# A change to a kernel

A Trainium2 kernel in raw Bass. Each change is traced through the code before it is run; then its result is given, and at the end why.

## The inputs

From the reference program:

~~~python
kernel_name = 'mk_conv_preact_d4_conv_nchw16_r2_52a106'
~~~

The reference program's inputs, by name, type and shape:

~~~text
x: float32 [8, 16, 64, 64]
L0_conv_W: float32 [4, 4, 48, 48, 3, 3]
L0_conv_b: float32 [4, 4, 48]
L1_conv_weight: float32 [16, 16, 3, 3]
L2_conv_base_weight: float32 [16, 16, 9, 9]
L2_conv_spline_weight: float32 [16, 16, 9, 9, 8]
L2_conv_spline_scaler: float32 [16, 16, 9, 9]
L2_conv_bias_weight: float32 [16]
L3_conv_combinator: float32 [16, 144]
L3_conv_bias: float32 [16]
~~~

## The kernel

This version passes the check below. Parts that the changes do not touch are left out, as marked.

~~~python
from contextlib import ExitStack
import numpy as np
import concourse.bass as bass
from concourse import mybir
P = 128
C = 16
WD = 64
HT = 64
PIX = 512
B = 8
K3 = 3
NG = 3
# ... lines 13 to 32 left out
HOFF = EVEN
SEG = 1 + EVEN + TS
# ... lines 35 to 40 left out
SLOTS_O = 4
# ... lines 42 to 54 left out
        self.rows = 6 * C if self.m == 3 else P
# ... lines 56 to 75 left out
ROW_AT = (0, EVEN, RW)
# ... lines 77 to 79 left out
def terms(kind, h, s):
    todo = []
    if kind == "33":
        own, rest = (-1, LEAD), (2 * LEAD - 1, 3 * LEAD)
        for dx in range(K3):
            at = shifted(own, s, dx)
            todo += [(0, at, P, dx * 96), (1, at, P, dx * 96), (0, at, P, 288 + dx * 96)]
# ... lines 87 to 94 left out
    if kind in ("22", "21", "31"):
        n = 2 if kind == "22" else 3
        for dy in range(n):
            for dx in range(2):
                at, tile = ROW_AT[h + dy] + dx, (n - 1 - dy) * 2 + 1 - dx
                todo += [(0, at, P, tile * P), (1, at, P, tile * P), (0, at, P, (2 * n + tile) * P)]
# ... lines 101 to 125 left out
def build(nc, x, l0w, l0b, l1w, l2base, l2spline, l2scale, l2bias, l3w, l3bias, consts, out):
# ... lines 127 to 155 left out
    TOTP, TOTCH = pieces_before[-1], chunks_before[-1]
# ... lines 157 to 161 left out
        user.update((q, s) for q in halves)
# ... lines 163 to 174 left out
    TURNS = ["cell0", "cell1"] + [TURN_STEPS[step] for step in sorted(TURN_STEPS)]
# ... lines 176 to 190 left out
    with ctx:
        def sb(name, shape, dt=F32):
            return ctx.enter_context(nc.sbuf_tensor(name, shape, dt))
        def sem(name):
            return ctx.enter_context(nc.semaphore(name))
        X = sb("X", [P, B, PIX])
        S = sb("S", [P, SLOTS_K * PIECE + SLOTS_S * SSLOT])
        F = sb("F", [P, SLOTS_F * 2 * PIECE], F32R)
        WA = sb("WA", [P, WA_SIZE], F32R)
        WX = sb("WX", [P, 8 * P + 1600], F32R)
        W3 = sb("W3", [P, 2, 4, P], F32R)
# ... lines 202 to 230 left out
        W1 = WX[:, 0:8 * P].rearrange("p (a t m) -> p a t m", a=2, m=P)
# ... lines 232 to 266 left out
        PB = [ctx.enter_context(nc.psum_tensor(f"PB{i}", [P, 512], F32)) for i in range(8)]
        OUT_BANK = PB[0:2]
        SPLINE_BANK = (PB[5], PB[6], PB[0])
        RING_BANK = PB[3:7]
        LAST_BANK = PB[3:5]
        BIAS_BANK = PB[0]
        STAT_BANK = (PB[7], PB[2])
        TR_BANK = PB[7]
# ... lines 275 to 291 left out
        wa_clear = sem("wa_clear")
# ... lines 293 to 300 left out
        w1_loaded, w2_loaded, w3_loaded = sem("w1_loaded"), sem("w2_loaded"), sem("w3_loaded")
        mv_ready = sem("mv_ready")
        group_ready = sem("group_ready")
# ... lines 304 to 307 left out
        dve_step = sem("dve_step")
# ... lines 309 to 312 left out
        evac_done = sem("evac_done")
# ... lines 314 to 335 left out
        def dma_total(dmas):
            return 16 * len(list(dmas))
# ... lines 338 to 425 left out
        def taps_view(name, part):
            rows, size, skip, n, step, first, run = taps_shape(name)
            every = WT[0:rows, part, 0:size].rearrange("p (n f) -> p n f", f=step)
            return every[:, skip:skip + n, first:first + run]
        def turned_view(name):
            rows, _, _, n, _, _, run = taps_shape(name)
            return TR_BANK[0:rows, 0:n * run].rearrange("p (n f) -> p n f", f=run)
# ... lines 433 to 460 left out
        def cell_spread(cell):
            def to(rows, at, n, t=None):
                dst = WA[rows, W_AT[cell.k] + at:W_AT[cell.k] + at + n].bitcast(F32)
# ... lines 464 to 466 left out
            if cell.m == 3:
# ... lines 468 to 471 left out
                at, g = (576, 2) if cell.n_in == 3 else (0, 0)
                for rows in (low, high):
                    yield to(rows, at, 288), taps[0, :, g]
                yield to(low, at + 288, 192), taps[1, :, g, :, 96:288]
                yield to(high, at + 288, 96), taps[1, :, g, :, 0:96]
# ... lines 477 to 502 left out
        def single_spread(to):
            for part in range(2):
                src = WT[0:C, part, 0:720].bitcast(F32).rearrange("p (x f) -> p x f", x=5)
                for s in range(2):
                    blocks = [(s * 4 * C + y * C, 0, 4 - y) for y in range(4)]
                    blocks += [(side * HALO + s * C, 2, (5, 0)[side]) for side in range(2)]
                    for row, tile, first in blocks:
                        dst = to[row:row + C, part, tile:tile + 2, :].bitcast(F32)
                        yield (dst.rearrange("p d (s f) -> p (d s) f", s=2),
                               src[:, s:s + 4, first * C:(first + 4) * C])
# ... lines 513 to 580 left out
        def _(sp):
# ... lines 582 to 598 left out
            def store_outputs(s):
                if s // B < NC - 1:
                    sp.wait_ge(evac_done, chunks_before[s + 1])
# ... lines 602 to 657 left out
        def _(pool):
# ... lines 659 to 674 left out
            def clear_taps(name):
                n = TURN_AT[name]
                before = TURNS[n - 2]
                if before in ("circular", "conv"):
                    loaded, to = (w1_loaded, W1) if before == "circular" else (w3_loaded, W3)
                    pool.wait_ge(loaded, dma_total(single_spread(to)))
# ... lines 681 to 693 left out
            def spread_single(name, b):
                to, loaded = (W1, w1_loaded) if name == "circular" else (W3, w3_loaded)
# ... lines 696 to 698 left out
                dmas = list(single_spread(to))
# ... lines 700 to 767 left out
            for s in range(STEPS):
# ... lines 769 to 797 left out
                for name, at in (("circular", 5 * B + 6), ("conv", 9 * B + 7)):
                    if at <= s < at + 3:
                        spread_single(name, s - at)
# ... lines 801 to 819 left out
                if k < NC - 1:
                    pool.wait_ge(evac_done, chunks_before[s + 1])
# ... lines 822 to 829 left out
            pool.wait_ge(out_done, TOTCH)
# ... lines 831 to 845 left out
            pool.wait_ge(w3_loaded, dma_total(single_spread(W3)))
# ... lines 847 to 872 left out
        def _(act):
# ... lines 874 to 900 left out
            def evacuate(s, chunks):
# ... lines 902 to 904 left out
                for c in chunks:
                    n = chunks_before[s] + c
                    at = 1 + (c // 2 * HOFF + c % 2 * (SEG + 1) if cell.m == 3 else c * HOFF)
                    act.wait_ge(out_done, n + 1)
                    act.activation(wide(to[:, at:at + TS])[:, :, 0:RX], pixels(RING_BANK[n % SLOTS_O][0:cell.rows, :]),
                                   ACT.Relu, bias=BIAS[0:cell.rows, k:k + 1]).then_inc(evac_done, 1)
# ... lines 911 to 967 left out
                act.wait_ge(k_ns, b + 1)
            def hats(n):
                b, g = divmod(n, KAN_SETS)
                if n >= 2:
                    act.wait_ge(near, n - 1)
                    act.wait_ge(far, n - 1)
                for j in range(GROUP):
                    t = g * GROUP + j % 2 * 2 + j // 2
                    last = act.activation(AA[n % 2][:, j * TS:(j + 1) * TS], NS[b % 2], ACT.Abs, scale=2.5,
                                          bias=CB[:, t:t + 1])
                last.then_inc(kan_u, 1)
                act.wait_ge(kan_u, n + 1)
                if n >= 2:
                    act.wait_ge(feat_ready, n - 1)
                if n == 0:
                    act.wait_ge(added[0], B)
                act.activation(A2[n % 2], AA[n % 2], ACT.Square, scale=3.0 ** 0.5).then_inc(kan_a2, 1)
                if n >= 2:
                    act.wait_ge(feat_lo, n - 1)
                act.activation(U2[n % 2], AA[n % 2], ACT.Square, scale=-1.0, bias=TWOS[:, 0:1]).then_inc(kan_v2, 1)
            def feature_hi(n):
                b, g = divmod(n, KAN_SETS)
                act.wait_ge(feat_ready, n + 1)
                if b:
                    act.wait_ge(tile_used, used(b - 1, f"group{g}"))
                    act.wait_ge(halo_rows[g], b * 8 * 16)
                elif g == 0:
                    act.wait_ge(out_done, TOTCH)
                else:
                    act.wait_ge(l1_done, B)
                act.activation(GROUP_TILES[g][:, :, :, 0], U2[n % 2].rearrange("p (o t f) -> p o t f", o=2, t=2),
                               ACT.Relu).then_inc(feat_hi, 1)
            def l3_rows(b):
                act.wait_ge(norm_ready, EVENT_AT[2, b])
                if b:
                    act.wait_ge(l3_lo, b)
                skewed(NS3, b).then_inc(l3_ns, 1)
                act.wait_ge(l3_ns, b + 1)
                if 0 < b <= B - 3:
                    act.wait_ge(l3_done, b)
                act.activation(l3_slot(b)[:, 0, 0], NS3, ACT.Copy).then_inc(l3_hi, 1)
            act.wait_ge(ns_clear, 1)
            act.wait_ge(lo_ready, TOTP)
            kan_image(0)
            hats(0)
            l1_rows(B - 1)
            for n in range(ROUNDS):
                b, g = divmod(n, KAN_SETS)
                if n:
                    feature_hi(n - 1)
                if g == 0:
                    if b:
                        act.wait_ge(silu_lo, b)
                    act.activation(SILU, NS[b % 2], ACT.Tanh, scale=0.5).then_inc(tanh_ready, 1)
                else:
                    act.wait_ge(silu_ready, b + 1)
                    if b:
                        act.wait_ge(tile_used, used(b - 1, "silu"))
                        act.wait_ge(halo_rows[KAN_SETS], b * 64)
                    act.activation(FR[:, 2, 0, 0], SILU, ACT.Copy).then_inc(silu_hi, 1)
                    if b + 1 < B:
                        kan_image(b + 1)
                if n + 1 < ROUNDS:
                    hats(n + 1)
                if g == 0 and b == 3:
                    act.wait_ge(edge_done, 2)
                if g == 0 and b >= 3:
                    l3_rows(b - 3)
            feature_hi(ROUNDS - 1)
            for b in range(B - 3, B):
                if b == B - 2:
                    act.wait_ge(l3_clear, 2)
                l3_rows(b)
        @block.vector
        def _(dve):
            steps = iter(range(1, 10000))
            nc.vector.memset(WT[:, :, :].bitcast(F32), 0.0).then_inc(wt_clear, 1)
            nc.vector.memset(XS[:, :, :], 0.0)
            gaps = flat[:, 2 * PIECE:4 * PIECE].rearrange("p (t f) -> p t f", t=4)
            nc.vector.memset(gaps[:, :, LEAD:HOFF], 0.0)
# ... lines 1048 to 1054 stand in the diff
                nc.vector.tensor_tensor(taps_view(name, 1), turned_view(name), taps_view(name, 0).bitcast(F32),
                                        ALU.subtract).then_inc(turned_lo, 1)
            dve.wait_ge(const_loaded, 6 * 16)
            for yi in range(YI):
                nc.vector.tensor_copy(BN_REP[:, yi], BN_IN[:, :])
                last = nc.vector.tensor_copy(OB_REP[:, yi], OB_IN[:, :])
            last.then_inc(bias_rep, 1)
            turned_lo_part("cell0")
            for i in range(HALF):
                dve.wait_ge(x_loaded[i], 4 * 16)
                dve.wait_ge(x_loaded_pool[i], 4 * 16)
                for s in range(2):
                    last = nc.vector.tensor_copy(X[s * 4 * C:(s + 1) * 4 * C, 2 * i].rearrange("p (y w) -> p y w", w=RX),
                                                 XROW[0:4 * C, i].rearrange("p y (w s) -> p s y w", s=2)[:, s])
                last.then_inc(x_split, 1)
            turned_lo_part("cell1")
            for b in range(B):
                if b % 2:
                    dve.wait_ge(x_split_act, b // 2 + 1)
                else:
                    dve.wait_ge(x_split, b // 2 + 1)
                last = nc.vector.bn_stats(STATS[:, b], X[:, b])
            last.then_inc(dve_step, 1)
            dve.wait_ge(dve_step, next(steps))
            for b in range(B):
                last = nc.vector.bn_aggr(MV[:, b], STATS[:, b])
            last.then_inc(dve_step, 1)
            dve.wait_ge(dve_step, next(steps))
            def squares(cols):
                m, v = MV[:, cols, 0], MV[:, cols, 1]
                nc.vector.tensor_tensor(NV[:, cols], m, m, ALU.mult).then_inc(dve_step, 1)
                dve.wait_ge(dve_step, next(steps))
                nc.vector.scalar_tensor_tensor(v, v, GN_EPS, NV[:, cols], ALU.add, ALU.add).then_inc(mv_ready, 1)
            def group_stats(cols, n):
                dve.wait_ge(group_ready, n)
                g = GM[:, cols, :].rearrange("p b a -> p (b a)")
                nc.vector.tensor_scalar(g, STAT_BANK[n % 2][:, 2 * cols.start:2 * cols.stop], -1.0, None, ALU.mult)\
                    .then_inc(dve_step, 1)
                dve.wait_ge(dve_step, next(steps))
                m, v = GM[:, cols, 0], GM[:, cols, 1]
                nc.vector.tensor_tensor(NV[:, cols], m, m, ALU.mult).then_inc(dve_step, 1)
                dve.wait_ge(dve_step, next(steps))
                nc.vector.scalar_tensor_tensor(VE[:, cols], NV[:, cols], -1.0, v, ALU.mult, ALU.subtract)\
                    .then_inc(nv_ready, 1)
            def image_stats(blk, b):
                par = EVENT_AT[blk, b] % B
                nc.vector.bn_stats(STATS[:, par], X[:, b]).then_inc(dve_step, 1)
                dve.wait_ge(dve_step, next(steps))
                nc.vector.bn_aggr(MV[:, par], STATS[:, par]).then_inc(dve_step, 1)
                dve.wait_ge(dve_step, next(steps))
                squares(slice(par, par + 1))
            def tail(blk, b):
                n = EVENT_AT[blk, b]
                if n > B:
                    dve.wait_ge(norm_ready, n - B)
                group_stats(slice(n % B, n % B + 1), n)
            squares(slice(0, B))
            group_stats(slice(0, B), 1)
            dve.wait_ge(bias_done, 1)
            bank = BIAS_BANK[:, 0:NG * C].rearrange("p (a r g) -> p a r g", a=4, r=4)
            bias = BIAS[:, :].rearrange("p (a r) -> p a r", a=4)
            for g in range(NG):
                rows = slice(32 * g, 32 * (g + 1))
                nc.vector.tensor_copy(bias[rows, 0:3, 1:3], bank[rows, 0:3, 1:3, g])
            for r, g in ((0, DOWN), (3, UP)):
                last = nc.vector.tensor_scalar(bias[:, 0:3, r], bank[:, 0:3, r, g], SIDE[:, 1:2], None, ALU.mult)
            last.then_inc(dve_step, 1)
            dve.wait_ge(dve_step, next(steps))
            for r in (0, 3):
                nc.vector.scalar_tensor_tensor(bias[:, 0:3, r], bank[:, 0:3, r, RIGHT], SIDE[:, 0:1], bias[:, 0:3, r],
                                               ALU.mult, ALU.add)
            nc.vector.tensor_copy(bias[:, 3, 0:3], bank[:, 3, 0:3, DOWN])
            nc.vector.tensor_copy(bias[:, 3, 3:4], bank[:, 3, 3:4, RIGHT])
            nc.vector.tensor_copy(OB[:, :], BIAS_BANK[:, 64:66]).then_inc(bias_ready, 1)
            u, w, f, cube = (EDGE[:, i, :] for i in range(4))
            nc.vector.scalar_tensor_tensor(f, CB[:, 0:BASES], -1.0, CB[:, 0:BASES], ALU.mult, ALU.max)\
                .then_inc(dve_step, 1)
            dve.wait_ge(dve_step, next(steps))
            nc.vector.tensor_scalar(u, f, 2.0, 2.0, ALU.min, ALU.subtract)
            nc.vector.tensor_scalar(w, f, 1.0, 1.0, ALU.min, ALU.subtract).then_inc(dve_step, 1)
# ... lines 1135 to 1188 left out
            for s in range(STEPS):
# ... lines 1190 to 1194 left out
                if k == NC - 1:
                    dve.wait_ge(evac_done, chunks_before[s + 1])
# ... lines 1197 to 1309 left out
        def _(pe):
            pe.wait_ge(const_loaded, 6 * 16)
            pe.wait_ge(wa_clear, 1)
# ... lines 1313 to 1320 left out
            def turn(name):
                n = TURN_AT[name]
                if n > 1:
                    pe.wait_ge(turned_lo, n - 1)
                view = turned_view(name)
                if name == "kan":
                    pe.wait_ge(kan_ready, 2)
                    for t in range(FEATS):
                        for dx in range(K3):
                            last = nc.tensor.matmul(view[:, order_at(t), (2 - dx) * C:(3 - dx) * C],
                                                    KAN[:, t * K3 + dx, :], REP, start=True, stop=True)
                elif name in ("circular", "conv"):
                    pe.wait_ge(single_loaded, 32)
                    raw = RAW_ONE[0][:, :].rearrange("o (c t) -> o t c", t=TAPS) if name == "circular" \
                        else RAW_ONE[1][:, :].rearrange("o (t c) -> o t c", t=TAPS)
                    for q in range(TAPS):
                        ky, kx = divmod(q, K3)
                        tap = TAPS - 1 - q if name == "circular" else q
                        last = nc.tensor.matmul(view[:, 2 - kx, (2 - ky) * C:(3 - ky) * C], raw[:, tap, :],
                                                IDF[0:C, 0:C], start=True, stop=True)
                else:
                    k = int(name[4:])
                    cell = cells[k]
                    pe.wait_ge(raw_loaded[k % 2], 16 * (k // 2 + 1))
                    raw = RAW[k % 2][:, :].rearrange("o (i t) -> o t i", t=TAPS)
                    groups = [g for g, _, _ in cell.outs]
                    step = groups[1] - groups[0] if cell.m > 1 else 1
                    pick = IDF[:, :].rearrange("o (g c) -> o g c", c=C)[:, groups[0]:groups[-1] + 1:step]
                    for q in range(TAPS):
                        ky, kx = divmod(q, K3)
                        if cell.m == 3:
                            to = view.rearrange("p (x o) f -> p x o f", o=3)[:, kx, :, (2 - ky) * C:(3 - ky) * C]
                        elif cell.m == 2:
                            to = view[:, 2 - kx, (2 - ky) * HALO:(3 - ky) * HALO]
                        else:
                            to = view[:, 2 - kx, (2 - ky) * C:(3 - ky) * C]
                        last = nc.tensor.matmul(to, raw[:, q, 0:cell.n_in * C], pick, start=True, stop=True)
                last.then_inc(turned, 1)
            PRODUCTS = ((0, 0), (0, 1), (1, 0))
            def products(bank, todo, open_, close):
                todo = [(weights[wp], moving[fp]) for weights, moving in todo for wp, fp in PRODUCTS]
                for n, (weights, moving) in enumerate(todo):
                    last = nc.tensor.matmul(pixels(bank[:, :]), weights, moving,
                                            start=open_ and n == 0, stop=close and n == len(todo) - 1)
                return last
            def at_shift(tile, rows, dx):
                return [wide(tile[0:rows, part])[:, :, dx:dx + RX] for part in range(2)]
            def cell_step(s):
                k, b = divmod(s, B)
                cell = cells[k]
                if b == 0:
                    pe.wait_ge(w_loaded[k % 2], w_after[k])
                per_piece = cell.chunks // cell.pieces
                for p in range(cell.pieces):
                    i = pieces_before[s] + p
                    pe.wait_ge(hi_ready, i + 1)
                    pe.wait_ge(lo_ready, i + 1)
                    for c in range(per_piece):
                        n = chunks_before[s] + p * per_piece + c
                        if n >= SLOTS_O:
                            pe.wait_ge(evac_done, n - SLOTS_O + 1)
                        bank = pixels(RING_BANK[n % SLOTS_O][0:cell.rows, :])
                        h, parity = (c, 0) if cell.m < 3 else divmod(c, 2)
                        todo = terms(cell.kind, h, parity)
                        for j, (part, at, rows, tile) in enumerate(todo):
                            first = W_AT[k] + tile
                            base = part * (PATCH if cell.kind == "21" else PIECE) + at
                            last = nc.tensor.matmul(bank, WA[0:rows, first:first + cell.rows],
                                                    wide(FZ[0:rows, i % SLOTS_F, base:base + TS])[:, :, 0:RX],
                                                    start=j == 0, stop=j == len(todo) - 1)
                        last.then_inc(out_done, 1)
            def single_step(bank, weights, own, halo):
                todo = [((weights[:, 0, 1 - dx], weights[:, 1, 1 - dx]), at_shift(own, P, dx)) for dx in range(2)]
                products(bank, todo, True, False)
                todo = [((weights[:, 0, 3 - dx], weights[:, 1, 3 - dx]), at_shift(halo, P, dx))
                        for dx in range(2)]
                return products(bank, todo, False, True)
            def l1_step(j):
                z = j % SLOTS_1
                pe.wait_ge(l1_lo, j + 1)
                pe.wait_ge(l1_halo[z], 8 * 16 * (j // SLOTS_1 + 1))
# ... lines 1402 to 1407 stand in the diff
                             start=True, stop=True)
            nc.tensor.matmul(BIAS_BANK[:, 64:66], OB_REP[:, :, :].rearrange("k y c -> k (y c)"), IDF[0:2, 0:2],
                             start=True, stop=True).then_inc(bias_done, 1)
            turn("cell1")
# ... lines 1412 to 1417 stand in the diff
                if (k, b) in TURN_STEPS:
                    turn(TURN_STEPS[k, b])
                if k == NC - 1:
                    if b == 0:
                        pe.wait_ge(w1_loaded, dma_total(single_spread(W1)))
                        pe.wait_ge(bias_ready, 1)
                    if b >= 1:
# ... lines 1425 to 1440 stand in the diff
                return [W2[:, own_tile(part, order_at(t), 1 - dx):][:, 0:P] for part in range(2)]
            def halo_step(bank, t, close):
                todo = [([W2[:, halo_weights(part, t, 1 - dx):][:, 0:P] for part in range(2)],
                         at_shift(halo_tile(t), P, dx)) for dx in range(2)]
                return products(bank, todo, False, close)
            def l3_step(b):
                z = max(0, b - B + 3)
                pe.wait_ge(l3_lo, b + 1)
                pe.wait_ge(l3_halo[z], 4 * 16 * (b + 1 if z == 0 else 1))
                if b >= 2:
                    pe.wait_ge(out_staged, b - 1)
                single_step(LAST_BANK[b % 2], W3, l3_slot(b)[:, 0], l3_slot(b)[:, 1]).then_inc(l3_done, 1)
            def halo_steps(b, g):
                bank = SPLINE_BANK[b % 3]
                if g == 1:
                    pe.wait_ge(halo_rows[KAN_SETS], (b + 1) * 64)
                    halo_step(bank, PAIRS - 1, False)
                pe.wait_ge(halo_rows[g], (b + 1) * 8 * 16)
                halo_step(bank, 2 * g, False)
                halo_step(bank, 2 * g + 1, g == 1).then_inc(tile_used, 1)
            pe.wait_ge(evac_done, TOTCH)
            for b in range(B):
                bank = SPLINE_BANK[b % 3]
                if b >= 2:
                    group_means(2, b - 2)
                if b == 2:
                    pe.wait_ge(added[1], B - 1)
                if b >= 3:
                    pe.wait_ge(added[2], b - 2)
                for g in range(KAN_SETS):
                    pe.wait_ge(feat_hi, KAN_SETS * b + g + 1)
                    pe.wait_ge(feat_lo, KAN_SETS * b + g + 1)
                    todo = [(own_weights(t, dx), at_shift(feature(t), P, dx))
                            for t in range(GROUP * g, GROUP * (g + 1)) for dx in range(2)]
                    products(bank, todo, g == 0, False).then_inc(tile_used, 1)
                    if g == 0:
                        if b < 2:
                            group_means(1, (5, 7)[b])
                        if b == 1:
                            pe.wait_ge(edge_done, 2)
                        if b:
                            halo_steps(b - 1, 0)
                            halo_steps(b - 1, 1)
                        pe.wait_ge(silu_hi, b + 1)
                        pe.wait_ge(silu_lo, b + 1)
                        todo = [(own_weights(BASES, dx), at_shift(feature(BASES), P, dx)) for dx in range(2)]
                        products(bank, todo, False, False).then_inc(tile_used, 1)
                        if b >= 3:
                            l3_step(b - 3)
                if b == 0:
                    group_means(1, 6)
            group_means(2, B - 2)
            halo_steps(B - 1, 0)
            halo_steps(B - 1, 1)
            l3_step(B - 3)
            group_means(2, B - 1)
            l3_step(B - 2)
            l3_step(B - 1)
_INS = ["x", "L0_conv_W", "L0_conv_b", "L1_conv_weight", "L2_conv_base_weight", "L2_conv_spline_weight",
        "L2_conv_spline_scaler", "L2_conv_bias_weight", "L3_conv_combinator", "L3_conv_bias"]
def shape_constants():
    n_sel = TRIPLE * P + NG * 3 * HALO
    c = np.zeros((P, P + NG * C + CB_COLUMNS + n_sel), np.float32)
    ch = np.arange(P) % C
    c[:, 0:P] = (ch[:, None] // 2 == ch[None, :] // 2) / 16.0
    c[0:NG * C, P:P + NG * C] = np.eye(NG * C)
    at = P + NG * C
    for i in range(BASES):
        c[:, at + i] = 3.5 - i
    for t in range(3):
        c[:, at + BASES + t] = 3.5 - (3 * t + np.arange(P) // HALO)
    for side in range(2):
        c[:, at + BASES + 3 + side] = np.arange(P) // C % 2 == side
    for j in range(YI):
        c[:, at + BASES + 5 + j] = np.abs(np.arange(P) // C - j) <= 1
    for g in range(C // NJ):
        c[:, at + BASES + 5 + YI + g] = np.arange(P) // C == g
    for o in range(C):
        c[:, at + BASES + 5 + 2 * YI + o] = ch == o
    at += CB_COLUMNS
    ky, k_c = np.arange(KC) // C, np.arange(KC) % C
    for j in range(YI):
        s = at + j % TRIPLE * P
        c[0:KC, s:s + P] += (np.arange(P) // C == j + ky[:, None] - 1) & (ch == k_c[:, None])
    rows = np.arange(3 * HALO)
    for g in range(NG):
        s = at + TRIPLE * P + g * 3 * HALO
        c[0:KC, s:s + 3 * HALO] = ((rows // HALO == g) & (ky[:, None] == 2 * (rows // C % 2))
                                   & (rows % C == k_c[:, None]))
    return c
def kernel(**inputs):
    import concourse.bacc as bacc
    from concourse.bass_utils import run_bass_kernel_spmd
    nc = bacc.Bacc("TRN2", target_bir_lowering=False, num_devices=1)
    arrays, args = {}, []
    for name in _INS:
        a = np.ascontiguousarray(inputs[name])
        arrays[f"in_{name}"] = a
        args.append(nc.dram_tensor(f"in_{name}", a.shape, mybir.dt.from_np(a.dtype), kind="ExternalInput").ap())
    consts = shape_constants()
    arrays["in_consts"] = consts
    args.append(nc.dram_tensor("in_consts", consts.shape, mybir.dt.float32, kind="ExternalInput").ap())
    out = nc.dram_tensor("out_0", (B, C, YI * YB, WD), mybir.dt.float32, kind="ExternalOutput").ap()
    build(nc, *args, out)
    r = run_bass_kernel_spmd(nc, [arrays], core_ids=[0])
    return r.results[0]["out_0"]
~~~

## The check

Each version is built for the chip and then run in the instruction-level simulator with its race detector on. The run must end, and the outputs must be finite and agree with the reference within bounds. A version can fail by a data race, a semaphore race, a deadlock, NaN or inf, wrong values, a read of memory that it has not written, or a refusal by the build. The simulator fills memory that was never written with NaN and refuses most reads of bytes that still belong to an earlier tile.

## Change 1, to the kernel above

~~~diff
--- before.py
+++ after.py
@@ -1048,7 +1048,7 @@
             for first in (960, 2016, 2496, 2976):
                 nc.vector.memset(WA[4 * C:P, first:first + 96].bitcast(F32), 0.0)
             nc.vector.memset(W1[4 * C:P, :, 2:4].bitcast(F32), 0.0)
-            nc.vector.memset(W3[4 * C:P, :, 2:4].bitcast(F32), 0.0).then_inc(wa_clear, 1)
+            nc.vector.memset(W3[:, :, :, :].bitcast(F32), 0.0).then_inc(wa_clear, 1)
             nc.vector.memset(ST[:, :, :], 0.0).then_inc(st_clear, 1)
             def turned_lo_part(name):
                 dve.wait_ge(turned_hi, TURN_AT[name])
@@ -1402,6 +1402,12 @@
                 if j >= 2:
                     pe.wait_ge(added[1], j - 1)
                 single_step(OUT_BANK[j % 2], W1, F1[:, z, :, 0:TS], F1[:, z, :, TS:2 * TS]).then_inc(l1_done, 1)
+            def keep_warm(bank, at, weights, operand, n, rows, step, width):
+                flat_in = operand.rearrange("p a t m -> p (a t m)")[:, 0:rows * step]
+                for i in range(n):
+                    nc.tensor.matmul(bank[:, at:at + rows * width].rearrange("p (y w) -> p y w", w=width),
+                                     weights[:, 0, 0], flat_in.rearrange("p (y w) -> p y w", w=step)[:, :, 0:width],
+                                     start=True, stop=True)
             turn("cell0")
             pe.wait_ge(bias_rep, 1)
             nc.tensor.matmul(BIAS_BANK[:, 0:NG * C], BN_REP[:, :, :].rearrange("k y c -> k (y c)"), IDF[:, :],
@@ -1412,6 +1418,8 @@
             pe.wait_ge(mv_ready, 1)
             nc.tensor.matmul(STAT_BANK[1][:, 0:2 * B], G[:, :], MV[:, :, :].rearrange("p b a -> p (b a)"),
                              start=True, stop=True).then_inc(group_ready, 1)
+            for rows, step, width in ((1, 512, 512), (8, 65, 64), (16, 33, 32), (16, 32, 32)):
+                keep_warm(PB[3], 0, W3, W3, 16, rows, step, width)
             for s in range(STEPS):
                 k, b = divmod(s, B)
                 cell_step(s)
@@ -1425,16 +1433,21 @@
                         group_means(0, b - 1)
                     if b >= 4:
                         l1_step(b - 4)
+                        keep_warm(TR_BANK, 32, W1, W1, 6, 1, 480, 480)
                     if b >= 6:
                         group_means(1, b - 6)
             group_means(0, B - 1)
             l1_step(B - 4)
+            keep_warm(TR_BANK, 32, W1, W1, 6, 1, 480, 480)
             group_means(1, 2)
             l1_step(B - 3)
+            keep_warm(TR_BANK, 32, W1, W1, 6, 1, 480, 480)
             group_means(1, 3)
             l1_step(B - 2)
+            keep_warm(TR_BANK, 32, W1, W1, 6, 1, 480, 480)
             group_means(1, 4)
             l1_step(B - 1)
+            keep_warm(TR_BANK, 32, W1, W1, 6, 1, 480, 480)
             pe.wait_ge(w2_loaded, W2_DMAS)
             pe.wait_ge(w3_loaded, dma_total(single_spread(W3)))
             def own_weights(t, dx):
~~~

### Trace

1. The hunks, in order.
- Hunk 1: the DVE memset of `W3[4 * C:P, :, 2:4]` becomes one of all of `W3` (128 partitions, 2x4x128 = 1024 words). It still increments `wa_clear`.
- Hunk 2: defines `keep_warm`, made of PE matmuls with `start=True, stop=True` and no wait or increment.
- Hunk 3: before the step loop, 4 x 16 such matmuls into `PB[3]` columns 0:512. `W3` is both stationary and moving.
- Hunk 4: after `l1_step(b - 4)` in the last cell, 6 matmuls into `TR_BANK` (`PB[7]`) columns 32:512 from `W1`. The same six follow `l1_step` of B-4, B-3, B-2 and B-1, with B = 8.

2. Shapes of hunk 3. `rows * step` is 512, 520, 528 and 512, all within 1024. `rows * width` is 1x512, 8x64, 16x32 and 16x32, so 512 each time. That is one 2 KiB fp32 bank, and `weights[:, 0, 0]` is [128, 128]. Both operands are F32R in SBUF and the output is F32 in PSUM, so the shapes are legal.

3. Shapes of hunk 4. `W1` is `WX[:, 0:8 * P]` viewed as [P, 2, 4, P]; flattened and cut, it gives 480 columns. Output columns 32 to 511 stay inside bank 7. `keep_warm` calls `operand.rearrange` on `W3`, which is the tensor itself, while other code slices first. The model's own form `tensor.rearrange(...)` allows for this, and no printed line refutes it.

4. Are the `W3` bytes written before the warm reads? Hunk 1 writes all 1024 words and increments `wa_clear`. PE opens with `pe.wait_ge(wa_clear, 1)`, so every word read is a finite zero. The old partial memset would have left NaN here, and hunk 1 is what supplies the bytes.

5. Could the conv taps be spread into `W3` while the warm matmuls read it? `spread_single("conv", ...)` starts at s = 9*8+7 = 79. Before that, the pool passes `pool.wait_ge(evac_done, chunks_before[s + 1])` for earlier steps. Each `evac_done` follows `act.wait_ge(out_done, n + 1)`, and `out_done` comes from PE matmuls issued after the warm ones. PE matmuls complete in program order, so the reads are over. The same chain puts the memset before the DMAs. Any aliasing of `W3` with another buffer would be in unprinted lines; the printed allocation is separate.

6. `PB[3]` as a destination. Its next user is chunk n = 0 of `RING_BANK`, written by PE with `start=j == 0`. ACT reads the bank only after `out_done` >= 1. The warm zeros are overwritten, and no other engine is shown in bank 3 this early.

7. Is `W1` complete when hunk 4 reads it? PE waits at b = 0 for `w1_loaded` to reach `dma_total(single_spread(W1))`. Tiles 0:2 get blocks at `s * 64 + y * 16`, which covers all 128 rows. For tiles 2:4 the spread fills low rows and the memset fills rows 64 up. `l1_step` uses the same tensor, and reading it again is harmless at b = 4 to 7. After `l1_step(7)` six more reads follow the last `l1_done`. Whether `W2` overlays `WX` and its loads start on `l1_done` lies in lines left out, so it stays open.

8. Who else uses bank 7? `STAT_BANK = (PB[7], PB[2])` and `TR_BANK = PB[7]`. `group_stats` reads `STAT_BANK[n % 2][:, 2 * cols.start:2 * cols.stop]` on DVE after `dve.wait_ge(group_ready, n)`. The columns are at most 0:16. Columns 32:512 share no byte with them, and `start=True` clears bits, not data, so the statistics survive in value.

9. Disjoint columns are not enough, though. The Trainium skill's PSUM page says that a TensorE write and a VectorE read in one bank and quadrant at one time collide even at disjoint columns, and that the guard must be by bank. The check counts a bank conflict as a race. Does an ordering exist?

10. Number the events. The first group statistic is n = 1 (`PB[2]`). In the printed PE order the last cell gives (0,0) = 2, (0,1) = 3, (0,2) = 4, (0,3) = 5, (0,4) = 6, (0,5) = 7, (1,0) = 8, (0,6) = 9, (1,1) = 10, (0,7) = 11, (1,2) = 12, (1,3) = 13, (1,4) = 14. The body of `EVENT_AT` is left out, but this is the order PE issues them in. Even events read bank 7.

11. Trip b = 4: `group_means(0, 3)` is n = 5 in `PB[2]`, then `l1_step(0)`, then six writes to `PB[7]`. Event 4 was a trip earlier, and its DVE read may well be over through unprinted waits in `group_means`.

12. Trip b = 5: `group_means(0, 4)` is n = 6 and writes `PB[7]`. DVE may then read `PB[7]` in `tail(0, 4)`. PE goes on to `l1_step(1)`, whose printed waits are `l1_lo` >= 2 and `l1_halo`; `added[1]` is waited on only for j >= 2. Those concern image 1, whose statistic was event 3. Nothing printed ties them to the DVE read of event 6. `keep_warm` then writes bank 7 with no wait, so read and write are unordered.

13. Does a later trip close by itself? At the tail, `group_means(1, 2)` is n = 12 in `PB[7]`, followed by `l1_step(5)` with `added[1]` >= 4 and then the writes. If DVE adds image 3 after the read of event 12, that pair is ordered; the lines are left out. Event 14, `group_means(1, 4)`, is followed by `l1_step(7)` with `added[1]` >= 6 and stands the same way. Trip 5 lacks even this wait.

14. Did the code before rely on bank separation? Every event has its own columns `n % B`, and yet two banks alternate. That use of two banks fits keeping PE off the bank that DVE is reading. The new writes always take bank 7, whatever the parity of the event.

15. Weighing. Hunks 1 and 3 close through `wa_clear` and the `out_done` to `evac_done` chain. No deadlock can arise, since no wait is added. No value changes, since nothing reads columns 32:512 after these writes without a fresh write. The `PB[7]` writes beside DVE's statistic reads have no printed ordering, first plainly at b = 5. The possible `WX` reuse after the last `l1_done` would be the same class of fault. The remaining doubt is that hidden waits behind `l1_lo` may order the read. The forecast is a data race by PSUM bank conflict.

Verdict before the run: it fails with a data race (chance of passing: 39 in 100).

### Result

The version failed with a data race.

~~~text
PsumBankConflict: PSUM bank conflict (core 0): PE WRITE(PB7) and the earlier DVE READ(PB7) both use PSUM bank 7, partitions 0-31, and nothing orders them: the earlier instruction is DVE instruction #668 and engine PE is only synchronized with DVE instructions through #667.
Prior Instruction I-5664 : DVE TensorScalarPtr wait:S[group_ready]>=4 out=[dt.float32@GM_set+8:[[16, 128], [1, 2]]] in=[dt.float32@PB7_set+8:[[512, 128], [1, 2]], -1] op0=AluOpType.mult reverse0=False op1=AluOpType.bypass reverse1=False apply_transpose=False is_tensor_scalar_addr=False is_scalar_tensor_tensor=False is_tensor_tensor_scan=False negate_second_output=False  update:S[dve_step]++1
Current Instruction I-10981 :  PE Matmult out=[dt.float32@PB7_set+32:[[512, 128], [1, 480]]] in=[dt.float32r@WX_set:[[2624, 128], [1, 480]], dt.float32r@WX_set:[[2624, 128], [1, 128]]] start_tensor_calc=True stop_tensor_calc=True tile_size=(128, 128) tile_position=(0, 0) 
~~~

## Trying a fix

The message pairs a PE write of `PB7` columns 32:512, read from `WX`, with DVE #668, which read `PB7` at column 8 after `group_ready` >= 4; PE is synchronized only through DVE #667. By step 10's count, event 4 is `group_means(0, 2)`, issued at b = 3. The `keep_warm` line after `l1_step(b - 4)` follows with no wait for that read, so the read step 11 thought likely over is not ordered, and step 12's event 6 is the same slip. Disjoint columns do not help, and the four tail calls share the fault. One repair is a bank whose DVE reads PE has already waited for. `OUT_BANK[j % 2]`, after the waits in `l1_step`, is one: `single_step` overwrites it next. All eight bursts move there, which also puts their `W1` reads before `l1_done`.

~~~diff
--- before.py
+++ after.py
@@ -1402,4 +1402,5 @@
                 if j >= 2:
                     pe.wait_ge(added[1], j - 1)
+                keep_warm(OUT_BANK[j % 2], 32, W1, W1, 6, 1, 480, 480)
                 single_step(OUT_BANK[j % 2], W1, F1[:, z, :, 0:TS], F1[:, z, :, TS:2 * TS]).then_inc(l1_done, 1)
             def keep_warm(bank, at, weights, operand, n, rows, step, width):
@@ -1434,19 +1435,14 @@
                     if b >= 4:
                         l1_step(b - 4)
-                        keep_warm(TR_BANK, 32, W1, W1, 6, 1, 480, 480)
                     if b >= 6:
                         group_means(1, b - 6)
             group_means(0, B - 1)
             l1_step(B - 4)
-            keep_warm(TR_BANK, 32, W1, W1, 6, 1, 480, 480)
             group_means(1, 2)
             l1_step(B - 3)
-            keep_warm(TR_BANK, 32, W1, W1, 6, 1, 480, 480)
             group_means(1, 3)
             l1_step(B - 2)
-            keep_warm(TR_BANK, 32, W1, W1, 6, 1, 480, 480)
             group_means(1, 4)
             l1_step(B - 1)
-            keep_warm(TR_BANK, 32, W1, W1, 6, 1, 480, 480)
             pe.wait_ge(w2_loaded, W2_DMAS)
             pe.wait_ge(w3_loaded, dma_total(single_spread(W3)))
~~~

For j = 0 `bias_ready` has freed `PB[0]`, for j = 1 `PB[1]` has no earlier reader shown, and from j = 2 `added[1]` >= j - 1 covers the last read. The first real product starts its group afresh, so values should hold. No wait or count is added, and `l1_done` now follows every `W1` read. The remaining risk is an unprinted user of these banks or an unseen conflict over the enlarged `W3` memset; both look small. Chance of passing: 88 in 100.

The patched version passed the check.

The run confirms that no conflict is left once the bursts write `OUT_BANK[j % 2]`; the patched version was not run on a chip. The patch cures the fault. It gives up the burst after the last `l1_step`, and each `l1_done` now comes six matmuls later. "the four tail calls share the fault" is unproven: the run stopped at an earlier pair, and waits left out may order the tail reads. "step 12's event 6 is the same slip" is unproven for the same reason.

## Why change 1 failed

Two engines must be ordered per PSUM bank and quadrant, whichever columns they touch; the rule comes from the message and the Trainium skill's PSUM page. Before the change, the statistics alternated between the two banks of `STAT_BANK`, and no filler write entered `PB[7]`; any further order lies in left-out lines.

On a chip, a TensorE write that overlaps a VectorE read there raises `PSUM_COLLISION`, and the read may return wrong data. That overlap was not run.

The trace in hindsight. The forecast was right. Step 9 decided it, applying the bank rule to disjoint columns; step 10 supplied the event numbers.

Step 11 misjudged its pair: event 4's "DVE read may well be over through unprinted waits". The message names exactly that read as unordered. The step rested on left-out lines of `group_means`. Step 15 is therefore false in "first plainly at b = 5": the first open write is at b = 4. Step 15's "nothing reads columns 32:512" is unsupported as well. Step 8 counts only the statistics, but `turned_lo_part` reads `turned_view(name)` in `TR_BANK`, and that view runs past column 32; the lines that place those turns and reads are left out.

The failing run supports step 10's numbering for event 4. The runs do not settle step 12's pair at event 6, step 13's doubts about events 12 and 14, or the `WX` doubt of step 7. The patched version has no `W1` warm reads after the last `l1_done`, so its pass does not test that doubt.

To carry over. When filler matmuls are added to a PSUM bank that another engine reads or writes, find for each such access in the same quadrants the wait that orders it against the filler; disjoint columns do not help, and a read issued one trip earlier is not thereby finished.
